# A change to a kernel

A Trainium2 kernel in raw Bass. Each change is traced through the code before it is run; then its result is given, and at the end why.

## The inputs

From the reference program:

~~~python
kernel_name = 'mk_gnn_preln_d2_gnn_r8_310ea3'
~~~

The reference program's inputs, by name, type and shape:

~~~text
x: float32 [6250, 64]
src: int32 [206250]
dst: int32 [206250]
L0_gnn_W1: float32 [64, 128]
L0_gnn_b1: float32 [128]
L0_gnn_W2: float32 [128, 128]
L0_gnn_b2: float32 [128]
L0_gnn_W3: float32 [128, 128]
L0_gnn_b3: float32 [128]
L0_gnn_W4: float32 [128, 64]
L0_gnn_b4: float32 [64]
L1_gnn_WM1: float32 [64, 128]
L1_gnn_bM1: float32 [128]
L1_gnn_WM2: float32 [128, 128]
L1_gnn_bM2: float32 [128]
L1_gnn_WM3: float32 [128, 64]
L1_gnn_bM3: float32 [64]
L1_gnn_WU1: float32 [128, 128]
L1_gnn_bU1: float32 [128]
L1_gnn_WU2: float32 [128, 128]
L1_gnn_bU2: float32 [128]
L1_gnn_WU3: float32 [128, 64]
L1_gnn_bU3: float32 [64]
~~~

## The kernel

This version passes the check below. Parts that the changes do not touch are left out, as marked.

~~~python
import numpy as np
import concourse.bass as bass
from concourse import mybir
from contextlib import ExitStack
FP32 = mybir.dt.float32
BF16 = mybir.dt.bfloat16
I32 = mybir.dt.int32
I16 = mybir.dt.int16
FP32R = mybir.dt.float32r
FP16 = mybir.dt.float16
U16 = mybir.dt.uint16
U8 = mybir.dt.uint8
FP8 = mybir.dt.float8e4
ALU = mybir.AluOpType
ACT = mybir.ActivationFunctionType
AX = mybir.AxisListType
P = 128
N = 6250
E = 206250
F = 64
H = 128
NW = -(-N // P)
NCH = -(-E // P)
EP = (NCH + 1) * P
FAR = 64 * P
RUN = 64
# ... lines 27 to 37 stand in the diff
GROUP = 32
GROUPS = P // GROUP
HOT_RING = 5
CNT_RING = 3
SHORT = 3
TURNS = [(0, 3), (3, 5), (5, 7)]
KEY_RING = 4
A_RING = 2
STEP = 4
SPANS = [(0, 2), (2, 6), (6, 10), (10, 14), (14, 18)] + [(w, min(w + 2 * STEP, NW)) for w in range(18, NW, 2 * STEP)]
PIECE = 7
PIECES = NW // PIECE
BLOCKS = -(-NW // 4)
FIRST_PAIR = [lo // 2 for lo, hi in SPANS]
assert 4 * 512 <= NW * (P - FX) and NW <= 49 and 2 * P * NU < FAR and NW % PIECE == 0 and E % N == 0
class Phase:
    def __init__(self, nc, tag, sems):
        self.nc, self.tag, self.ctx, self.sems = nc, tag, ExitStack(), sems
    def sb(self, name, shape, dt=FP32):
        return self.ctx.enter_context(self.nc.sbuf_tensor(f"{self.tag}_{name}", shape, dt))
    def ps(self, name, shape, dt=FP32):
        return self.ctx.enter_context(self.nc.psum_tensor(f"{self.tag}_{name}", shape, dt))
    def sem(self, name):
        return self.sems.enter_context(self.nc.semaphore(f"{self.tag}_{name}"))
    def __enter__(self):
        return self
    def __exit__(self, *error):
        return self.ctx.__exit__(*error)
def group_of(u):
    return max(g for g, first in enumerate(FIRST_PAIR) if first <= u)
def steps(u):
    return 8 if u == 0 else 7
def base(u):
    return 8 + 7 * (u - 1) if u else 0
def nodes_of(u, k):
    if u == 0:
        return range(16 * k, 16 * k + 16)
    return range(20 * k - 12 * (k > SHORT), 20 * k + 20 - 12 * (k >= SHORT))
def counted_with(s):
    u, q = divmod(s, GROUPS)
    return base(u) + 1 + max(k for k in range(steps(u)) if nodes_of(u, k).start < GROUP * (q + 1))
def span_of(w):
    return w * (E // N) - (ROWS - E // N) // 2
# ... lines 81 to 89 stand in the diff
    with Phase(nc, "build", sems) as ph:
        sb = ph.sb
# ... lines 92 to 98 stand in the diff
        node64 = sb("node64", [P, NW])
        grid_lo = sb("grid_lo", [P, P], BF16)
        grid_a = sb("grid_a", [P, NA], BF16)
        ident_b = sb("ident_b", [P, P], BF16)
        minus_b = sb("minus_b", [P, P], BF16)
        small_b = sb("small_b", [P, P], BF16)
        piv = sb("piv", [P, NU], I16)
        pair_node = sb("pair_node", [P, NU])
        piv_off = sb("piv_off", [P, NU, 2], BF16)
        span_base = sb("span_base", [P, 2 * NU])
        lane_share = sb("lane_share", [P, P], BF16)
# ... lines 110 to 115 stand in the diff
        tag_parts = sb("tag_parts", [P, 2, NW])
        tile_no = sb("tile_no", [P, 2 * STEP, RUN], I16)
        scaled = sb("scaled", [P, 2 * STEP, RUN])
        keys_t = sb("keys_t", [P, KEY_RING, 2, P, 2], BF16)
        pairs = [sb(f"cnts{i}", [P, 2, NW, P // 2], U16) for i in range(A_RING)]
        cnts = [t[:, :, :, :].bitcast(FP8) for t in pairs]
        stats = sb("stats", [P, 5, NW])
        eps = sb("eps", [P, 1])
        hot_lo = [sb(f"hot_lo{i}", [P, GROUP, P], BF16) for i in range(HOT_RING)]
        hot_a = [sb(f"hot_a{i}", [P, P, NA], FP16) for i in range(2)]
        tmp = pairs[A_RING - 1][:, :, :, :].rearrange("p t w f -> p (t w f)").bitcast(FP32).rearrange("p (w f) -> p w f", f=F)
        ps_cnt = [ph.ps(f"ps_cnt{i}", [P, 2, 512]) for i in range(CNT_RING)]
        ps_out = [ph.ps(f"ps_out{i}", [P, 2, 256]) for i in range(2)]
        ps_key = [bank[:, :, :].bitcast(BF16)[:, :, 1024 - P:1024] for bank in ps_cnt]
        first_keys = [ps_key[2], ps_key[0], ps_cnt[0][:, :, :].bitcast(BF16)[:, :, 1024 - 2 * P:1024 - P]]
        ps_start = [bank[:, :, LOOK * P:LOOK * (P + 1)] for bank in ps_cnt]
        span_rows, span_before = [hot_lo[1 + i][:, 0:NU, :].bitcast(I16) for i in range(2)]
        past, jump = [hot_a[1][:, :, :].bitcast(BF16).rearrange("p c a -> p (c a)")[:, i * NU * P:(i + 1) * NU * P]
                      .rearrange("p (u e) -> p u e", e=P) for i in range(2)]
        consts = ph.sem("constants_ready")
# ... lines 136 to 142 stand in the diff
        selected = ph.sem("rows_selected")
        signed = ph.sem("rows_signed")
        ranked = ph.sem("starts_ranked")
        starts_known = ph.sem("starts_known")
        edges_in = [ph.sem(f"edges_in{g}") for g in range(len(SPANS))]
        keyed = ph.sem("keyed")
        keys_copied = ph.sem("keys_copied")
        hot_ready = ph.sem("hot_ready")
        first_turned = ph.sem("first_keys_turned")
        counted = ph.sem("counted")
        copied = ph.sem("counts_copied")
        summed_out = ph.sem("window_summed")
        totalled = ph.sem("totalled")
        stored = [ph.sem(f"stored{i}") for i in range(A_RING)]
        summed, averaged, centred, squared, squares_summed, rooted, inverted, normalized = (
            ph.sem("norm_" + n) for n in ("summed", "averaged", "centred", "squared", "squares_summed", "rooted",
                                          "inverted", "normalized"))
        part0, rest, part1, rest2, part2 = (ph.sem(n) for n in ("part0", "rest", "part1", "rest2", "part2"))
        shares = [slice(NW * i // 4, NW * (i + 1) // 4) for i in range(4)]
        def wide(row, w):
            return stats[:, row, w, None].broadcast_to([P, w.stop - w.start, F])
        def both(u):
            return min(2, NW - 2 * u)
        sevenths = [slice(q * PIECE, (q + 1) * PIECE) for q in range(PIECES)]
        def left_over(q):
            return ps_out[q % 2][:, :, :].rearrange("p t f -> p (t f)")[:, 0:PIECE * F].rearrange("p (w f) -> p w f", f=F)
        with nc.Block() as block:
# ... lines 170 to 176 stand in the diff
                for u in range(NU):
                    sp.wait_ge(copied, base(u + 1))
                    for i in range(PIECES):
                        sp.dma_start(dram["counts"][i, :, 2 * u:2 * u + both(u), :],
                                     pairs[u % A_RING][:, 0:both(u), i * PIECE:(i + 1) * PIECE, :].bitcast(U8).rearrange("p w c d -> p w (c d)")
                                     ).then_inc(stored[u % A_RING], 16)
                for i in range(A_RING):
                    sp.wait_ge(stored[i], 16 * PIECES * len(range(i, NU, A_RING)))
            @block.gpsimd
            def _(pool):
                kw = dict(allow_small_or_imprecise_dtypes=True)
                for t in range(2):
                    nc.gpsimd.iota(pair_node[t * ROWS:(t + 1) * ROWS, :], [[2 * P, NU]], t * P, 0, **kw).then_inc(consts, 1)
                pool.wait_ge(consts, 2)
                nc.gpsimd.iota(grid_lo[:, :], [[1, P]], 0, 0, **kw).then_inc(consts, 1)
                nc.gpsimd.iota(ramp[:, :], [[1, P]], 0, 0, **kw).then_inc(consts, 1)
                nc.gpsimd.iota(part[:, :], [[0, 1]], 0, 1, **kw).then_inc(consts, 1)
                nc.gpsimd.memset(lane_share[:, :], -1.0 / P).then_inc(consts, 1)
                nc.gpsimd.memset(half[:, :], 0.5).then_inc(consts, 1)
                nc.gpsimd.memset(minus_half[:, :], -0.5).then_inc(consts, 1)
                nc.gpsimd.memset(row_step[:, :], float(P)).then_inc(consts, 1)
                inner = [w for w in range(NW) if first_row(w) == span_of(w)]
                nc.gpsimd.iota(span_base[:, inner[0]:inner[-1] + 1], [[P * (E // N), len(inner)]], P * span_of(inner[0]) - P // 2, 0, **kw
                               ).then_inc(consts, 1)
                for lo, hi in ((0, inner[0]), (inner[-1] + 1, NW)):
                    for w in range(lo, hi):
                        last = nc.gpsimd.memset(span_base[:, w:w + 1], float(P * first_row(w) - P // 2))
                    last.then_inc(consts, 1)
                nc.gpsimd.iota(node64[:, :], [[64 * P, NW]], 0, 64, **kw).then_inc(consts, 1)
                nc.gpsimd.iota(grid_a[:, :], [[1, NA]], 0, 0, **kw).then_inc(consts, 1)
                nc.gpsimd.memset(keys[:, :, NW:2 * NU, :], -1.0).then_inc(consts, 1)
                nc.gpsimd.iota(tag_parts[:, 0, :], [[0, NW]], 0, 1, **kw).then_inc(tags, 1)
                nc.gpsimd.iota(tag_parts[:, 1, :], [[P, NW]], TAG, 0, **kw).then_inc(tags, 1)
                nc.gpsimd.memset(parts66[:, :, 2, 0:FT:F + 1], 0.0).then_inc(tags, 1)
                def gather_edges(g, lo, hi):
# ... lines 212 to 227 stand in the diff
                v = nc.vector
                done = [0]
                def link(ins):
                    done[0] += 1
                    ins.then_inc(links, 1)
                    dve.wait_ge(links, done[0])
                def pass_pivots(u):
                    shape = [P, u.stop - u.start, P // 2, 2]
                    v.tensor_tensor(past[:, u, :].rearrange("p u (k t) -> p u k t", t=2),
                                    grid_lo[:, :].rearrange("p (k t) -> p k t", t=2)[:, None, :, :].broadcast_to(shape),
                                    piv_off[:, u, None, :].broadcast_to(shape), ALU.is_gt).then_inc(passed, 1)
                def row_jumps(i, u):
                    dve.wait_ge(span_in[i], 32)
                    v.tensor_tensor(jump[:, u, :], span_rows[:, u, :], span_before[:, u, :], ALU.subtract).then_inc(jumps, 1)
                def find_starts(k):
                    u, turns = look(k), min(2, NW - 2 * look(k).start)
                    by_pair = [t[:, :].rearrange("p (u t) -> p t u", t=2)[:, 0:turns, u] for t in (start_i, span_base)]
                    dve.wait_ge(ranked, k + 1)
                    v.tensor_tensor(by_pair[0], ps_start[k % CNT_RING][:, 0:turns, 0:u.stop - u.start], by_pair[1], ALU.add
                                    ).then_inc(starts_known, 1)
                def find_keys(g):
                    lo, hi = SPANS[g]
                    n = hi - lo
                    dve.wait_ge(edges_in[g], 16 * n)
                    src, dst = edges[:, lo:hi, :, 0], edges[:, lo:hi, :, 1]
                    link(v.tensor_scalar(tile_no[:, 0:n, :], src, 7, None, ALU.logical_shift_right))
                    v.scalar_tensor_tensor(keys[:, 0, lo:hi, :], tile_no[:, 0:n, :], float(-P), src, ALU.mult, ALU.add)
                    link(v.scalar_tensor_tensor(scaled[:, 0:n, :], dst, 64.0, tile_no[:, 0:n, :], ALU.mult, ALU.add))
                    v.tensor_tensor(keys[:, 1, lo:hi, :], scaled[:, 0:n, :],
                                    node64[:, lo:hi, None].broadcast_to([P, n, RUN]), ALU.subtract).then_inc(keyed, 1)
                def match(hot, grid, k, width, u, c, n):
                    shape = [P, n, width // 2, 2]
                    return v.tensor_tensor(hot.rearrange("p c (k t) -> p c k t", t=2),
                                           grid[:, :].rearrange("p (k t) -> p k t", t=2)[:, None, :, :].broadcast_to(shape),
                                           keys_t[:, u % KEY_RING, k, c:c + n, None, :].broadcast_to(shape), ALU.is_equal)
                def chunk_hots(u, c, n):
                    if c == 0:
                        dve.wait_ge(keys_copied, u + 1)
                        if u >= 2:
                            dve.wait_ge(counted, base(u - 1))
                    match(hot_a[u % 2][:, c:c + n, :], grid_a, 1, NA, u, c, n)
                def lane_hots(u, q):
                    s = u * GROUPS + q
                    if s >= HOT_RING:
                        dve.wait_ge(counted, counted_with(s - HOT_RING))
                    match(hot_lo[s % HOT_RING][:, :, :], grid_lo, 0, P, u, GROUP * q, GROUP).then_inc(hot_ready, 1)
                def total_pair(u):
                    n = both(u)
                    dve.wait_ge(summed_out, 2 * u + n)
                    v.tensor_reduce(sums[:, 2 * u:2 * u + n, :],
# ... lines 278 to 283 stand in the diff
                    v.tensor_scalar(stats[:, 1, shares[q]], stats[:, 0, shares[q]], 1.0 / F, None, ALU.mult).then_inc(averaged, 1)
                def norm_centre(q):
                    dve.wait_ge(averaged, q + 1)
                    v.tensor_tensor(h64[:, shares[q], :], xin[:, shares[q], :], wide(1, shares[q]),
                                    ALU.subtract).then_inc(centred, 1)
                def norm_squares(q):
                    dve.wait_ge(squared, q + 1)
                    v.tensor_reduce(stats[:, 2, shares[q]], tmp[:, shares[q], :], AX.X, ALU.add).then_inc(squares_summed, 1)
                def norm_invert():
                    dve.wait_ge(rooted, 1)
                    link(v.reciprocal(stats[:, 4, :], stats[:, 3, :]))
                def norm_scale(q):
                    v.scalar_tensor_tensor(h64[:, sevenths[q], :], h64[:, sevenths[q], :], 0.0, wide(4, sevenths[q]), ALU.max,
                                           ALU.mult).then_inc(normalized, 1)
                v.memset(eps[:, :], 1e-5 * SMALLEST ** 2)
                dve.wait_ge(consts, 5)
                v.tensor_scalar(ident_b[:, :], ramp[:, :], part[:, 0:1], None, ALU.is_equal)
                v.tensor_scalar(minus_b[:, :], ramp[:, :], part[:, 0:1], -1.0, ALU.is_equal, ALU.mult)
                dve.wait_ge(piv_in, 16)
                link(v.tensor_tensor(piv_off[:, :, :], piv[:, :, None].broadcast_to([P, NU, 2]),
# ... lines 304 to 330 stand in the diff
                lane_hots(0, 1)
                norm_invert()
                for q in range(PIECES):
                    norm_scale(q)
                chunk_hots(0, 2 * GROUP, GROUP)
                lane_hots(0, 2)
                find_keys(1)
                chunk_hots(0, 3 * GROUP, GROUP)
                lane_hots(0, 3)
                for u in range(1, NU):
                    if u > 1:
                        chunk_hots(u, 0, P)
                    for q in range(GROUPS):
                        if u == 1:
                            chunk_hots(u, GROUP * q, GROUP)
                        lane_hots(u, q)
                        if q == 0 and u >= 3:
                            total_pair(u - 3)
                        for g in range(2, len(SPANS)):
                            if (u, q) == keys_at(g):
                                find_keys(g)
                for u in range(NU - 3, NU):
                    total_pair(u)
                dve.wait_ge(totalled, NU)
                v.tensor_copy(seen_sums[:, 0:NW:2, :], sums[:, 0:NW:2, 0:1])
                link(v.tensor_copy(seen_sums[:, 1:NW:2, :], sums[:, 1:NW:2, F:FX]))
            @block.scalar
            def _(act):
                def copy_keys(u, b):
                    act.wait_ge(counted, b + 1)
                    if u >= KEY_RING:
                        act.wait_ge(hot_ready, GROUPS * (u - KEY_RING + 1))
                    nc.scalar.activation(keys_t[:, u % KEY_RING, :, :, :], ps_key[b % CNT_RING][:, :, :, None].broadcast_to([P, 2, P, 2]),
                                         ACT.Identity).then_inc(keys_copied, 1)
                def copy_counts(u, k):
                    b = base(u) + k
                    if k == 0 and u >= A_RING:
                        act.wait_ge(stored[u % A_RING], 16 * PIECES * (u // A_RING))
                        act.wait_ge(summed_out, 2 * (u - A_RING) + 2)
                    if k == 0 and u == A_RING - 1:
                        act.wait_ge(squares_summed, 4)
                    act.wait_ge(counted, b + 1)
                    n = both(u)
                    d = nodes_of(u, k)
                    nc.scalar.activation(pairs[u % A_RING][:, 0:n, :, d.start // 2:d.stop // 2],
                                         ps_cnt[b % CNT_RING][:, 0:n, 0:len(d) // 2 * NW].rearrange("p t (n a) -> p t a n", a=NW),
                                         ACT.Copy, bias=0.01, scale=256 / FP16_OF_BF16_ONE).then_inc(copied, 1)
                def sign_rows(k):
                    u = look(k)
                    n, turns = u.stop - u.start, min(2, NW - 2 * u.start)
                    act.wait_ge(selected, k + 1)
                    nc.scalar.activation(sign[:, 0:turns, u, :], ps_cnt[k % CNT_RING][:, 0:turns, 0:n * P].rearrange("p t (u e) -> p t u e", e=P),
                                         ACT.Sign, bias=half[:, 0:1]).then_inc(signed, 1)
                def copy_first_keys(u):
                    act.wait_ge(first_turned, 1 + (u > 0))
                    nc.scalar.activation(keys_t[:, u, :, :, :], first_keys[u][:, :, :, None].broadcast_to([P, 2, P, 2]),
                                         ACT.Identity).then_inc(keys_copied, 1)
                def copy_first(lo, hi):
                    for k in range(lo, hi):
                        copy_counts(0, k)
                def round0(q):
                    act.wait_ge(normalized, q + 1)
                    nc.scalar.activation(parts64[:, sevenths[q], 0, 0:F], h64[:, sevenths[q], :], ACT.Identity).then_inc(part0, 1)
                def round1(q):
                    act.wait_ge(rest, q + 1)
                    nc.scalar.activation(parts64[:, sevenths[q], 1, 0:F], left_over(q), ACT.Identity).then_inc(part1, 1)
# ... lines 397 to 408 stand in the diff
                    nc.scalar.activation(tmp[:, w, :], h64[:, w, :], ACT.Square).then_inc(squared, 1)
                act.wait_ge(squares_summed, 4)
                nc.scalar.activation(stats[:, 3, :], stats[:, 2, :], ACT.Sqrt, bias=eps[:, 0:1], scale=SMALLEST ** 2 / F).then_inc(rooted, 1)
                copy_first(0, 2)
                round0(0)
                round0(1)
                round0(2)
                round1(0)
                round0(3)
                round1(1)
                round2(0)
                round2(1)
                round0(4)
                copy_first(2, 4)
                round1(2)
                round0(5)
                round1(3)
                round2(2)
                round2(3)
                round0(6)
                copy_first_keys(1)
                copy_first_keys(2)
                round1(4)
                copy_first(4, 6)
                round1(5)
                round2(4)
                round2(5)
                round1(6)
                round2(6)
                copy_first(6, steps(0))
                for u in range(1, NU):
                    for k in range(steps(u)):
                        if k == SHORT and 0 < u < NU - 2:
                            copy_keys(u + 2, base(u) + k)
                        copy_counts(u, k)
            @block.tensor
            def _(pe):
                def turn_keys(u, to):
                    pe.wait_ge(keyed, group_of(u) + 1)
                    for k in range(2):
                        last = nc.tensor.transpose(to[:, k, :], keys[:, k, 2 * u:2 * u + 2, :].rearrange("p w e -> p (w e)"),
                                                   ident_b[:, :])
                    return last
                def count(u, k):
                    b = base(u) + k
                    d = nodes_of(u, k)
                    if b >= CNT_RING:
                        pe.wait_ge(copied, b - CNT_RING + 1)
                    if b in (2, 6):
                        pe.wait_ge(keys_copied, 1 if b == 2 else 3)
                    if k == SHORT and 0 < u < NU - 2:
                        turn_keys(u + 2, ps_key[b % CNT_RING])
                    for odd in range(2):
                        kind = (BF16, FP16)[odd]
                        for j, c in enumerate(d[odd::2]):
                            s = u * GROUPS + c // GROUP
                            if c % GROUP == 0:
                                pe.wait_ge(hot_ready, s + 1)
                            for t in range(both(u)):
                                e = slice(t * RUN, (t + 1) * RUN)
                                last = nc.tensor.matmul(ps_cnt[b % CNT_RING][:, t, j * NW:(j + 1) * NW],
                                                        hot_lo[s % HOT_RING][e, c % GROUP, :].bitcast(kind),
                                                        hot_a[u % 2][e, c, 0:NW].bitcast(kind),
                                                        start=(c == d[0]), stop=(c == d[-1]))
                    last.then_inc(counted, 1)
                def use(u, lo, hi):
                    for t in range(lo, hi):
                        w, c = 2 * u + t // (NW + 1), t % (NW + 1)
                        to = ps_out[u % 2][:, w % 2, 0:3 * FX].rearrange("p (t f) -> p t f", f=FX)
                        with_check = slice(w % 2, w % 2 + FX)
                        if t == 0:
                            pe.wait_ge(copied, base(u + 1))
                            if u == 0:
                                pe.wait_ge(part2, PIECES)
                                pe.wait_ge(tags, 5)
                            if u >= 2:
                                pe.wait_ge(totalled, u - 1)
                        if c < NW:
                            last = nc.tensor.matmul(to, cnts[u % A_RING][:, w % 2, c, :],
                                                    parts66[:, c, :, with_check], start=(c == 0), stop=False)
                        else:
                            last = nc.tensor.matmul(to, small_b[:, :], parts66[:, w, :, with_check],
                                                    start=False, stop=True)
                        if c == NW:
                            last.then_inc(summed_out, 1)
                def select_rows(k):
                    u = look(k)
# ... lines 496 to 502 stand in the diff
                    for t in range(turns):
                        nc.tensor.matmul(ps_cnt[k % CNT_RING][:, t, 0:n * P].rearrange("p (u e) -> p u e", e=P), lane_share[:, :],
                                         grid_lo[:, None, :].broadcast_to([P, n, P]), start=True, stop=False)
                    pe.wait_ge(jumps, 1 + (k > 0))
                    for j in range(n):
                        for t in range(turns):
                            e = slice(t * ROWS, (t + 1) * ROWS)
                            last = nc.tensor.matmul(ps_cnt[k % CNT_RING][:, t, j * P:(j + 1) * P], jump[e, u.start + j, :],
                                                    past[e, u.start + j, :], start=False, stop=(j == n - 1))
                    last.then_inc(selected, 1)
                def rank_rows(k):
                    pe.wait_ge(signed, k + 1)
                    for w in range(2 * look(k).start, min(2 * look(k).stop, NW)):
                        u, t = divmod(w, 2)
                        e = slice(t * ROWS, (t + 1) * ROWS)
                        to = ps_start[k % CNT_RING][:, t, u - look(k).start:u - look(k).start + 1]
                        nc.tensor.matmul(to, sign[:, t, u, :], minus_half[:, :], start=True, stop=False)
# ... lines 520 to 541 stand in the diff
                        pe.wait_ge(part2, q - 1)
                    nc.tensor.matmul(left_over(q), ident[:, :], h64[:, sevenths[q], :], start=True, stop=False)
                    nc.tensor.matmul(left_over(q), minus_b[:, :], parts64[:, sevenths[q], 0, 0:F], start=False, stop=True).then_inc(rest, 1)
                def take_second(q):
                    pe.wait_ge(part1, q + 1)
                    nc.tensor.matmul(left_over(q), minus_b[:, :], parts64[:, sevenths[q], 1, 0:F], start=False, stop=True,
                                     skip_group_check=True).then_inc(rest2, 1)
# ... lines 549 to 554 stand in the diff
                take_second(0)
                take_second(1)
                take_first(2)
                take_first(3)
                count_first(2, 4)
                take_second(2)
                take_second(3)
                pe.wait_ge(copied, 4)
                turn_keys(1, first_keys[1])
                turn_keys(2, first_keys[2]).then_inc(first_turned, 1)
                take_first(4)
                take_first(5)
                count_first(4, 6)
                take_second(4)
                take_second(5)
                take_first(6)
                take_second(6)
                count_first(6, steps(0))
                for u in range(1, NU):
                    for i, (lo, hi) in enumerate(TURNS):
                        third = 2 * (NW + 1) * i // len(TURNS), 2 * (NW + 1) * (i + 1) // len(TURNS)
                        if u == 1:
                            use(0, *third)
                        for k in range(lo, hi):
                            count(u, k)
                        if u > 1:
                            use(u - 1, *third)
                use(NU - 1, 0, both(NU - 1) * (NW + 1))
def counts_of(pattern):
    table, seen = [], {}
    for engine in pattern:
        seen[engine] = seen.get(engine, 0) + 1
        table.append((engine, seen[engine]))
    return table
RAW_RING = 4
WIDE_RING = 3
AHEAD = 2
EXPAND = counts_of(["pool"] * AHEAD + [("dve", "act")[(e % PIECES) % 2] for e in range(AHEAD, BLOCKS * PIECES)]
                   + [("dve", "act", "pool", "dve", "act", "pool", "dve")[e % PIECES] for e in range(BLOCKS * PIECES)])
LATER = BLOCKS * PIECES
ORDER = [(b, i) for b in range(BLOCKS) for i in range(PIECES)]
ORDER += [(b, i) for b in range(2) for i in range(PIECES - 1)] + [(b, PIECES - 1) for b in range(2)]
ORDER += [(b, i) for b in range(2, BLOCKS) for i in range(PIECES)]
LAST_PIECE = [LATER + ORDER[LATER:].index((b, PIECES - 1)) for b in range(BLOCKS)]
STEPS = ["m1", "m2", "m3", "ty", "w3", "w4", "tx", "th", "u3", "u2", "tu", "u1"]
def place(step, b):
    if step[0] == "u":
# ... lines 602 to 604 left out
    if b == BLOCKS - 1:
        first = {"w3": 0, "w4": 1, "tx": 2, "th": 5, "m1": 7, "m2": 8, "m3": 9, "ty": 10}
    elif b == BLOCKS - 2:
        first = {"w3": 1, "w4": 2, "tx": 3, "th": 8, "m1": 10, "m2": 11, "m3": 12, "ty": 13}
    else:
        first = {"w3": 1, "w4": 2, "tx": 3, "th": 6, "m1": 8, "m2": 9, "m3": 10, "ty": 13}
    return (b + 1) * PIECES + first[step]
# ... lines 612 to 616 left out
def windows(b):
    return slice(4 * b, min(4 * b + 4, NW))
def columns(b):
    return slice(4 * b * P, min(4 * b + 4, NW) * P)
def net(nc, sems, dram, xres, sums, hT, keys, seen_sums, ident, W, Bc, left, out):
    with Phase(nc, "net", sems) as ph:
        sb = ph.sb
        first = sb("first", [P, NW, 2 * H], FP32R)
# ... lines 625 to 701 left out
        def half(b):
            return slice(2 * P * (b % 2), 2 * P * (b % 2 + 1))
        def slot(b, j):
            at = (j % 2) * halves(b)[0] + j // 2
            return slice(at * P, (at + 1) * P)
# ... lines 707 to 721 left out
        with nc.Block() as block:
# ... lines 723 to 739 left out
            def _(pool):
# ... lines 741 to 757 left out
                def tally_keys(i):
                    w = slice(i * PIECE, (i + 1) * PIECE)
# ... lines 760 to 766 left out
                    for half in (32, 16, 8, 4, 2):
                        link(nc.gpsimd.tensor_tensor(tagged[:, :, :, 0:half], tagged[:, :, :, 0:half], tagged[:, :, :, half:2 * half],
# ... lines 769 to 782 left out
            def _(dve):
# ... lines 784 to 799 left out
                def split0(b):
# ... lines 801 to 803 left out
                    v.scalar_tensor_tensor(first[:, w, H:2 * H], biased[b % 2][:, 0:n, :], 0.0, first[:, w, 0:H].bitcast(FP32),
# ... lines 805 to 851 left out
                def take_h1(b):
# ... lines 853 to 865 left out
                    for t in range(rows // F):
                        to = slice(columns(b).start + t * cols, columns(b).start + (t + 1) * cols)
# ... lines 868 to 954 left out
            def _(act):
# ... lines 956 to 960 left out
                def copy0(b):
                    at = slice(half(b).start, half(b).start + halves(b)[0] * P)
# ... lines 963 to 976 left out
                def high0(b):
                    w = windows(b)
                    act.wait_ge(cut_ready, b + 1)
                    nc.scalar.activation(first[:, w, 0:H], cut[b % 2][:, 0:w.stop - w.start, :], ACT.Relu).then_inc(high_done, 1)
# ... lines 981 to 1046 left out
            def _(pe):
# ... lines 1048 to 1057 left out
                def layer0(b):
                    at = half(b).start
# ... lines 1060 to 1062 left out
                    for t, n in enumerate(halves(b)):
                        if n:
                            e = slice(t * F, (t + 1) * F)
# ... lines 1066 to 1083 left out
                def use1(e):
# ... lines 1085 to 1097 left out
                    for k in range(PIECE):
                        c = i * PIECE + k
                        for ps, lo in ((ps_hi, 0), (ps_lo, H)):
                            last = nc.tensor.matmul(ps[(b + 1) % 2][:, 0:n * P], first[:, c, lo:lo + H],
# ... lines 1102 to 1216 left out
def general(nc, sems, a, ident, W, Bc, left, out):
    with Phase(nc, "any", sems) as ph:
        sb = ph.sb
# ... lines 1220 to 1245 left out
        consts, x_in, x_out = ph.sem("consts"), ph.sem("x_in"), ph.sem("x_out")
        links = ph.sem("vector_links")
        summed, rooted = ph.sem("squares_summed"), ph.sem("rooted")
        steps, hot_ready, gathered, taken = (ph.sem(n) for n in ("steps", "hot_ready", "gathered", "taken"))
# ... lines 1250 to 1265 left out
        with nc.Block() as block:
# ... lines 1267 to 1274 left out
            def _(sp):
                with sp.If(flag(sp) > 0):
                    sp.dma_start(x[:, :, :], a["x"].rearrange("p (w f) -> p w f", f=F)).then_inc(x_in, 16)
# ... lines 1278 to 1288 left out
            def _(dve):
# ... lines 1290 to 1321 left out
                def add_columns(k):
                    p, width, acc, with_self = sums[k]
                    with dve.Fori(0, NCH) as i:
                        dve.wait_ge(column_in[k], i * 32 + 32)
                        v.tensor_copy(column_f[:, :], column[:, 1:2]).then_inc(steps, 1)
                        v.tensor_tensor(src_hot[:, :, :], pairs[:, None, :, 0].broadcast_to([P, NW, P]),
                                        lane[:, :, None].broadcast_to([P, NW, P]), ALU.is_equal).then_inc(hot_ready, 1)
# ... lines 1329 to 1331 left out
                        v.tensor_tensor(dst_hot[:, :, :], ramp[:, None, :].broadcast_to([P, NW, P]),
                                        local[:, :, None].broadcast_to([P, NW, P]), ALU.is_equal).then_inc(hot_ready, 1)
# ... lines 1334 to 1357 left out
                with dve.If(flag(dve) > 0):
                    v.memset(eps[:, :], 1e-5)
                    dve.wait_ge(consts, 3)
                    dve.wait_ge(x_in, 16)
# ... lines 1362 to 1377 left out
            def _(act):
# ... lines 1379 to 1386 left out
                def network(k):
                    hidden = nets[k][2]
                    for w in range(NW):
                        for m, (weight, bias) in enumerate(hidden):
# ... lines 1391 to 1403 left out
            def _(pe):
                def add_columns(k):
                    p, width, acc, with_self = sums[k]
                    with pe.Fori(0, NCH) as i:
                        pe.wait_ge(hot_ready, i * 2 + (2 * k * NCH + 2))
# ... lines 1409 to 1417 left out
                def network(k):
                    h, width, hidden, last, wide = nets[k]
                    pe.wait_ge(mlp_ready, k + 1)
                    for w in range(NW):
# ... lines 1422 to 1426 left out
                        for m, (weight, bias) in enumerate(hidden):
# ... lines 1428 to 1443 left out
def gnn(nc, a, out):
    with ExitStack() as ctx:
        def sb(name, shape, dt=FP32):
            return ctx.enter_context(nc.sbuf_tensor(name, shape, dt))
# ... lines 1448 to 1453 left out
        keys = sb("keys", [P, 2, 2 * NU, RUN], BF16)
# ... lines 1455 to 1486 left out
        def load_rest(sp):
# ... lines 1488 to 1490 left out
            for name in _INS[3:]:
                if name in W:
                    if name in TWICE:
                        for half in range(2):
                            sp.dma_start(W[name + "_twice"][half * F:(half + 1) * F, :], a[name]).then_inc(loaded, 16)
                    else:
                        sp.dma_start(W[name][:, :], a[name]).then_inc(loaded, 16)
                elif name in ROWS:
                    sp.dma_start(Bc[name][:, :], row(name)).then_inc(loaded, 16)
                    for half in range(2):
                        sp.dma_start(Bc[name + "_twice"][half * F:(half + 1) * F, :], a[name].rearrange("(f o) -> f o", o=1)).then_inc(loaded, 16)
# ... lines 1502 to 1508 left out
def kernel(**inputs):
# ... lines 1510 to 1517 left out
    spans = np.array([[first_row(min(2 * u + t, NW - 1)) for u in range(NU)] for t in range(2)])
    at = spans[:, None, :] + np.arange(ROWS)[None, :, None]
    pivots, before = rows[at, 0], rows[at - 1]
    pivots[:, 0, :] = -1
    before[:, 0, :, :] = P * (2 * np.arange(NU)[None, :, None] + np.arange(2)[:, None, None])
    arrays["in_piv"] = np.ascontiguousarray(pivots.reshape(P, NU))
    arrays["in_rows"] = np.ascontiguousarray(rows[at].reshape(P, NU * P))
    arrays["in_rows_before"] = np.ascontiguousarray(before.reshape(P, NU * P))
# ... lines 1526 to 1535 left out
~~~

## The check

Each version is built for the chip and then run in the instruction-level simulator with its race detector on. The run must end, and the outputs must be finite and agree with the reference within bounds. A version can fail by a data race, a semaphore race, a deadlock, NaN or inf, wrong values, a read of memory that it has not written, or a refusal by the build. The simulator fills memory that was never written with NaN and refuses most reads of bytes that still belong to an earlier tile. The race detector takes semaphore waits and drains, with what follows from them, as order. Queue order serves between TensorE's matmuls and transposes, except in the row-tile case below; on another engine it does not order a compute instruction's write after an earlier compute instruction's read, whatever the distance. It also counts as data races, when nothing orders them, two engines on one PSUM bank and 32-partition quadrant, reads included; two matmuls from different row tiles of one tiling mode into one bank and quadrant; and two Pool instructions in which different Q7 cores both read or both write the same 16 partitions, the cores being counted from each operand's start partition. A wait on an engine's compute instruction covers its earlier compute instructions. Most reads of SBUF or PSUM bytes last written under another tensor's name are refused, padding included.

## Change 1, to the kernel above

~~~diff
--- before.py
+++ after.py
@@ -27,11 +27,12 @@
 NU = -(-NW // 2)
 ROWS = 64
 LOOK = 3
-LOOKS = -(-NU // LOOK)
+LOOKS = -(-NU // LOOK) + 1
+AT_ONCE = 4
 NA = NW + NW % 2
 FX = F + 1
 FT = F + 2
-FXP = 3 * FT
+FXP = 3 * FT + 2
 TAG = 8192
 SMALLEST = 2.0 ** -9
 FP16_OF_BF16_ONE = 1.875
@@ -81,9 +82,13 @@
 def first_row(w):
     return min(max(span_of(w), 0), NCH - ROWS)
 def look(k):
-    return slice(LOOK * k, min(LOOK * k + LOOK, NU))
+    if k < 2:
+        return (slice(0, 1), slice(1, LOOK))[k]
+    return slice(LOOK * (k - 1), min(LOOK * k, NU))
 def found_with(w):
-    return w // 2 // LOOK
+    return w // 2 // LOOK + 1 if w > 1 else 0
+def asked_behind(w):
+    return -(-(w - AT_ONCE + 1) // 2)
 def keys_at(g):
     return FIRST_PAIR[g] - 2, 0
 def build(nc, sems, dram, a, xres, sums, keys, seen_sums, ident, load_rest):
@@ -92,7 +97,7 @@
         h64 = sums[:, :, 0:F]
         xin = xres[:, :, :]
         parts_pad = sb("parts_pad", [P, NW, FXP], BF16)
-        parts66 = parts_pad[:, :, :].rearrange("p w (t f) -> p w t f", f=FT)
+        parts66 = parts_pad[:, :, 0:3 * FT].rearrange("p w (t f) -> p w t f", f=FT)
         parts64 = parts66[:, :, :, 1:F + 1]
         ramp = sb("ramp", [P, P])
         part = sb("part", [P, 1])
@@ -110,6 +115,7 @@
         half = sb("half", [P, 1])
         minus_half = sb("minus_half", [P, 1], BF16)
         row_step = sb("row_step", [P, 1], BF16)
+        warm = sb("warm", [P, 1])
         sign = sb("sign", [P, 2, NU, P], BF16)
         start_i = sb("start_i", [P, 2 * NU], I32)
         edges = sb("edges", [P, NW, RUN, 2], I16)
@@ -136,7 +142,7 @@
         tags = ph.sem("tag_columns")
         links = ph.sem("vector_steps")
         piv_in = ph.sem("pivots_loaded")
-        x_in = ph.sem("x_loaded")
+        x_in = [ph.sem(f"x_loaded{i}") for i in range(4)]
         span_in = [ph.sem(f"span_in{i}") for i in range(2)]
         passed = ph.sem("pivots_passed")
         jumps = ph.sem("row_jumps")
@@ -170,7 +176,7 @@
             @block.sync
             def _(sp):
                 sp.dma_start(piv[:, :], a["piv"]).then_inc(piv_in, 16)
-                for i, u in enumerate((slice(0, LOOK), slice(LOOK, NU))):
+                for i, u in enumerate((look(0), slice(1, NU))):
                     sp.dma_start(span_rows[:, u, :], a["rows"].rearrange("p (u e) -> p u e", e=P)[:, u, :]).then_inc(span_in[i], 16)
                     sp.dma_start(span_before[:, u, :], a["rows_before"].rearrange("p (u e) -> p u e", e=P)[:, u, :]).then_inc(span_in[i], 16)
                 load_rest(sp)
@@ -212,16 +218,17 @@
                     for w in range(lo, hi):
                         if w == lo or found_with(w) != found_with(w - 1):
                             pool.wait_ge(starts_known, found_with(w) + 1)
+                        if w >= AT_ONCE:
+                            pool.wait_ge(hot_ready, asked_behind(w))
                         nc.gpsimd.indirect_dma_start(edges[:, w, :, :].rearrange("p e k -> p (e k)"), None, a["edges"],
                                                      bass.IndirectOffsetOnAxis(ap=start_i[:, w:w + 1], axis=0)
                                                      ).then_inc(edges_in[g], 16)
-                for g in range(0, 3):
-                    gather_edges(g, *SPANS[g])
+                gather_edges(0, *SPANS[0])
                 pool.wait_ge(tags, 3)
                 for t in range(2):
                     nc.gpsimd.tensor_scalar(parts66[:, :, t, 0:FT:F + 1], tag_parts[:, t, :, None].broadcast_to([P, NW, 2]), 1 / SMALLEST,
                                             None, ALU.mult).then_inc(tags, 1)
-                for g in range(3, len(SPANS)):
+                for g in range(1, len(SPANS)):
                     gather_edges(g, *SPANS[g])
             @block.vector
             def _(dve):
@@ -278,6 +285,7 @@
                                     ps_out[u % 2][:, 0:n, 0:3 * FX].rearrange("p w (t f) -> p w f t", t=3), AX.X,
                                     ALU.add).then_inc(totalled, 1)
                 def norm_total(q):
+                    dve.wait_ge(x_in[q], 16)
                     v.tensor_reduce(stats[:, 0, shares[q]], xin[:, shares[q], :], AX.X, ALU.add).then_inc(summed, 1)
                 def norm_mean(q):
                     dve.wait_ge(summed, q + 1)
@@ -304,27 +312,28 @@
                                      pair_node[:, :, None].broadcast_to([P, NU, 2]), ALU.subtract))
                 pass_pivots(look(0))
                 row_jumps(0, look(0))
-                pass_pivots(slice(LOOK, NU))
+                pass_pivots(slice(1, NU))
                 v.tensor_scalar(small_b[:, :], ramp[:, :], part[:, 0:1], SMALLEST, ALU.is_equal, ALU.mult)
                 dve.wait_ge(consts, 15)
                 find_starts(0)
-                row_jumps(1, slice(LOOK, NU))
-                for k in range(1, 3):
-                    find_starts(k)
-                dve.wait_ge(x_in, 16)
-                for q in range(4):
-                    norm_total(q)
-                for k in range(3, 6):
-                    find_starts(k)
+                row_jumps(1, slice(1, NU))
+                norm_total(0)
+                find_starts(1)
+                norm_total(1)
+                norm_total(2)
+                find_starts(2)
+                norm_total(3)
                 find_keys(0)
                 for q in range(4):
                     norm_mean(q)
                 for q in range(4):
                     norm_centre(q)
-                for k in range(6, LOOKS):
+                for k in range(3, 6):
                     find_starts(k)
                 chunk_hots(0, 0, GROUP)
                 lane_hots(0, 0)
+                for k in range(6, LOOKS):
+                    find_starts(k)
                 for q in range(4):
                     norm_squares(q)
                 chunk_hots(0, GROUP, GROUP)
@@ -397,12 +406,14 @@
                 def round2(q):
                     act.wait_ge(rest2, q + 1)
                     nc.scalar.activation(parts64[:, sevenths[q], 2, 0:F], left_over(q), ACT.Identity).then_inc(part2, 1)
-                act.dma_start(xin, a["x"].rearrange("p (w f) -> p w f", f=F)).then_inc(x_in, 16)
+                for i, w in enumerate(shares):
+                    act.dma_start(xin[:, w, :], a["x"].rearrange("p (w f) -> p w f", f=F)[:, w, :]).then_inc(x_in[i], 16)
                 act.wait_ge(consts, 7)
-                for k in range(0, 6):
+                nc.scalar.activation(warm[:, :], half[:, :], ACT.Sign)
+                for k in range(0, 3):
                     sign_rows(k)
                 copy_first_keys(0)
-                for k in range(6, LOOKS):
+                for k in range(3, LOOKS):
                     sign_rows(k)
                 for q, w in enumerate(shares):
                     act.wait_ge(centred, q + 1)
@@ -496,7 +507,7 @@
                     n = u.stop - u.start
                     if k >= CNT_RING:
                         pe.wait_ge(starts_known, k - CNT_RING + 1)
-                    if k == LOOKS - 1:
+                    if k == 5:
                         pe.wait_ge(keys_copied, 1)
                     pe.wait_ge(passed, 1 + (k > 0))
                     turns = min(2, NW - 2 * u.start)
@@ -520,22 +531,16 @@
                         last = nc.tensor.matmul(to, past[e, u, :], row_step[e, :], start=False, stop=True)
                     last.then_inc(ranked, 1)
                 pe.wait_ge(consts, 9)
-                select_rows(0)
-                rank_rows(0)
-                for k in range(1, 3):
+                for k in range(0, 3):
                     select_rows(k)
-                for k in range(1, 3):
-                    rank_rows(k)
-                for k in range(3, 6):
-                    select_rows(k)
-                for k in range(3, 6):
                     rank_rows(k)
                 pe.wait_ge(consts, 15)
                 turn_keys(0, first_keys[0]).then_inc(first_turned, 1)
-                for k in range(6, LOOKS):
-                    select_rows(k)
-                for k in range(6, LOOKS):
-                    rank_rows(k)
+                for first in range(3, LOOKS, 3):
+                    for k in range(first, min(first + 3, LOOKS)):
+                        select_rows(k)
+                    for k in range(first, min(first + 3, LOOKS)):
+                        rank_rows(k)
                 def take_first(q):
                     pe.wait_ge(part0, q + 1)
                     if q >= 2:
@@ -549,6 +554,7 @@
                 def count_first(lo, hi):
                     for k in range(lo, hi):
                         count(0, k)
+                pe.wait_ge(starts_known, LOOKS)
                 count_first(0, 2)
                 take_first(0)
                 take_first(1)
~~~

### Trace

1. The diff, hunk by hunk.
- Constants: `LOOKS` is one larger, `AT_ONCE = 4` is new, and `FXP` goes from 198 to 200.
- `look`, `found_with`, `asked_behind`: new partition of the 25 pairs, plus a gather throttle.
- `parts66` is cut from `parts_pad[:, :, 0:3 * FT]`.
- New tile `warm` [P, 1]; `x_in` becomes four semaphores.
- SP splits the row loads at pair 1.
- Pool: waits on `hot_ready` in `gather_edges`; groups 1 and 2 move behind the tag columns.
- DVE: `norm_total` waits per quarter; `find_starts` calls are reordered.
- ACT: four x loads, a warm-up Sign, and a split of `sign_rows` at 3.
- PE: the `keys_copied` wait moves to `k == 5`, select/rank is regrouped, and `starts_known >= LOOKS` is awaited before `count_first(0, 2)`.

2. Index arithmetic. NW = 49 and NU = 25, so LOOKS = 9 + 1 = 10. look(0) = 0:1, look(1) = 1:3, look(2) = 3:6, look(8) = 21:24, look(9) = slice(24, min(27, 25)) = 24:25. Every pair appears once. found_with(0) and (1) are 0; w = 2..5 give 0 + 1 = 1; w = 6 gives 1 + 1 = 2; w = 48 gives 8 + 1 = 9. This agrees with look. For k = 9, `turns` = min(2, 49 - 48) = 1, the one window that exists.

3. `parts_pad`. Rows are 200 elements, and the view splits the first 198 into 3 by 66. The largest element that `parts66[:, c, :, with_check]` reads is 2*66 + 65 = 197, so the two pad elements are never read. Columns 0 and 65 come from Pool, 1..64 from `round0/1/2`, as before. SBUF growth is 49*2*2 = 196 bytes plus `warm`; the total cannot be formed because other allocations are left out. The left-out lines could use `FXP` elsewhere; the printed ones do not.

4. `warm`. The Sign reads `half` after `act.wait_ge(consts, 7)`. Pool's increments: two pair_node iotas, grid_lo 3, ramp 4, part 5, lane_share 6, half 7. So `half` has landed. Nothing reads `warm`, and SBUF operands are legal on ScalarE.

5. x loads. Each quarter has its own semaphore, and `norm_total(q)` waits 16 on `x_in[q]`, the full count that the Trainium skill's DMA page asks for, with one semaphore per transfer in flight. `norm_centre(q)` reads the same quarter later, behind `averaged`. The removed `dve.wait_ge(x_in, 16)` therefore loses nothing.

6. Row loads and jumps. SP loads pairs 0:1 on `span_in[0]` and 1:25 on `span_in[1]`, two transfers each, and `row_jumps` waits 32. `row_jumps(1, slice(1, NU))` writes what looks 1..9 read. PE waits `passed` and `jumps` at 1 + (k > 0), so k = 1 waits for 2, which follow `pass_pivots(slice(1, NU))` and `row_jumps(1, ...)`.

7. First PE loop: select 0, rank 0, select 1, rank 1, select 2, rank 2. Could it stall? select(0) needs passed 1 and jumps 1; ACT signs 0; rank(0) needs signed 1; DVE `find_starts(0)` needs ranked 1, then issues `row_jumps(1)`, which frees select(1). `norm_total(0)` waits only on a DMA already issued by ACT. `find_starts(1)` and `(2)` need ranked 2 and 3, both produced in this loop without later DVE work. No cycle.

8. First key turn. `turn_keys(0, first_keys[0])` writes `ps_cnt[2]`, last used by look 2. Can DVE still be reading `ps_start[2]` there? The transposes wait `keyed >= 1`, and `find_keys(0)` stands after `find_starts(2)` on DVE, so that wait covers the read. ACT's sign read came before rank(2), through `signed >= 3`. The gathers needed for `find_keys(0)` are w = 0, 1 with `starts_known >= 1` and no throttle. ACT then runs `copy_first_keys(0)` directly after sign 2, matching PE's order.

9. Looks 3 to 9. With ring 3, select(3) waits starts_known 1, select(4) 2, select(5) 3. Look 5 is the first back in `ps_cnt[2]` after the turned keys; ACT may still be reading them, and the moved line `if k == 5: pe.wait_ge(keys_copied, 1)` orders that. select(6) waits starts_known 4, given by `find_starts(3)`, which needs ranked 4. PE ranks 3, 4, 5 before select(6). select(7) and (8) wait 5 and 6 likewise.

After `find_starts(5)`, DVE waits `keys_copied >= 1` in `chunk_hots(0, 0, GROUP)`, already raised by ACT. select(9) waits starts_known 7, which needs ranked 7, issued in the 6..8 batch ahead of it. ACT signs 3..9 in one loop with no other wait; it reaches the squares only after sign 9. DVE runs `norm_squares` after `find_starts(9)`. The order is consistent.

10. Counting into banks still read. Formerly all `find_starts` preceded `lane_hots(0, 0)`; now looks 6..9 follow it, so `hot_ready >= 1` no longer protects `ps_cnt[0..2]`. count(0, 0) and count(0, 1) have no `copied` wait because b < 3. The new `pe.wait_ge(starts_known, LOOKS)` asks for 10, the final value, which covers DVE's reads of looks 7, 8, 9. The ACT reads are covered through `signed` in rank_rows.

11. Aliases. `span_rows` and `span_before` lie in `hot_lo[1]` and `hot_lo[2]`; `past` and `jump` fill `hot_a[1]` (2*3200 = 6400 elements). The early DVE writes touch only `hot_a[0]` and `hot_lo[0]`. `lane_hots(0, 1)` writes `hot_lo[1]` after `find_starts(9)`; its wait on ranked 10 follows PE's wait on jumps 2, so the earlier same-engine read is ordered by a semaphore. `chunk_hots(1, ...)` overwrites `hot_a[1]` after ranked 10, hence after every PE read of `past` and `jump`. Closed by `dve.wait_ge(ranked, k + 1)`.

12. The throttle. Does a Pool wait on `hot_ready` form a ring with `edges_in`? w = 4 and 5 ask for 1, w = 6 for 2, w = 9 for 3, w = 13 for 5, w = 25 for 11, w = 48 for 23.
- `find_keys(1)` (w 2..5) stands after `lane_hots(0, 2)`, so hot_ready reaches 3 without it.
- `find_keys(2)` stands at (1, 0) after five lane_hots; it needs 3.
- Span 10..14 is at (3, 0): 13 available, 5 needed.
- Span 18..26 is at (7, 0): 29 available, 11 needed.
- Span 42..49 is at u = 19: 77 available, 23 needed.

The lane_hots ahead of each depend only on earlier key groups: pair u + 2 is turned in count(u), with its group's `find_keys` no later than (u, 0). PE's `turn_keys(1, ...)` needs keyed 2, after hot 3 at the latest, and the counts for k < 4 use nodes below 64, hots 0 and 1. No ring.

13. Tags. Pool's tag work after group 0 waits on tags 3, already issued by Pool, and raises it to 5 before any throttled gather. PE's `tags >= 5` is thus not behind the throttle. Only Pool increments `tags`, only DVE `hot_ready`, so the added waits meet single-engine counts.

14. Select with n = 1: the lane_share matmul starts columns 0:128, and the jump matmul j = 0 stops them; sign reads exactly 0:n*P. Row tile t still writes only bank t of its `ps_cnt`, so no two row tiles share a bank. Rank keeps columns 384..386.

15. No fault was found. The riskiest new access is count(0, 0) and its followers writing `ps_cnt` while late `find_starts` reads could be open; `pe.wait_ge(starts_known, LOOKS)` closes it. The second riskiest, look 5 over the first keys, is closed by the `k == 5` wait. The remaining uncertainty is the unseen space total and left-out lines. The forecast is a pass.

Verdict before the run: it passes the check (chance of passing: 88 in 100).

### Result

The version passed the check. It also gave the right result on a Trainium2 chip.

## Why change 1 passed

A near version failed with a data race:

~~~text
PsumBankConflict: PSUM bank conflict (core 0): DVE READ(build_ps_cnt0) and the earlier PE WRITE(build_ps_cnt0) both use PSUM bank 0, partitions 0-31, and nothing orders them: the earlier instruction is PE instruction #195 and engine DVE is only synchronized with PE instructions through #168.
Prior Instruction I-1800 :  PE Matmult out=[dt.float32@build_ps_cnt0_set+245:[[1024, 128], [1, 49]]] in=[dt.float16@build_hot_a0_set+550:[[6400, 64], [1, 49]], dt.float16@build_hot_lo0_set+1408:[[4096, 64], [1, 128]]] start_tensor_calc=False stop_tensor_calc=False tile_size=(64, 128) tile_position=(0, 0) 
[cut]
~~~

From that version to this one:

~~~diff
--- before.py
+++ after.py
@@ -555,4 +555,5 @@
                     for k in range(lo, hi):
                         count(0, k)
+                pe.wait_ge(starts_known, LOOKS)
                 count_first(0, 2)
                 take_first(0)
~~~

The version holds because every late read of the look banks is ordered before counting reuses them. The change moves `for k in range(6, LOOKS): find_starts(k)` behind `lane_hots(0, 0)`. Once `hot_ready` is 1, PE may start `count(0, 0)`, and for b < 3 no `copied` wait guards `ps_cnt[0..2]`. `pe.wait_ge(starts_known, LOOKS)` asks for 10, so all ten `find_starts` have finished reading.

The near version differs by that line alone. Its prior instruction, PE #195, writes `build_ps_cnt0` at offset 245 = 5·49, with hot_lo0 at 1408 = 11·128 and hot_a0 at 550 = 11·50: j = 5, c = 11 of `count(0, 0)`. The message does not print the DVE instruction. It is likely `find_starts(9)`, since 9 % 3 = 0 and look 6 is already ordered by `select_rows(9)`, which waits `starts_known` 7. The columns differ (245..293 against 384..), but the bank and partitions 0-31 are the same.

The deciding rule, two engines on one bank and 32-partition quadrant, reads included, comes from the message and the stated check, and the Trainium skill's PSUM page says the same. In the kernel before the change all `find_starts` stood ahead of `lane_hots(0, 0)`, so `hot_ready` protected them.

The trace in hindsight. Step 10 decided it: it saw that `hot_ready >= 1` no longer covers looks 6 to 9 and closed the gap with `starts_known` at 10, the line the near version lacked. The recount agrees: `asked_behind` gives 1, 1, 2, 3, 5, 11 and 23 for w = 4, 5, 6, 9, 13, 25 and 48, and 5, 13, 29 and 77 `lane_hots` stand ahead of the key groups named in step 12. The pass settles the space total left open in step 3 for this build. The uncertainty over left-out lines that step 15 kept is settled for the simulated run, and the chip run, reported apart, gave the right result too.

To carry over. When PSUM reads are moved behind the instruction whose semaphore used to release the bank's next writer, check that the writer waits for the last moved read, by bank and quadrant and not by column.
